# A change to a kernel

A Trainium2 kernel in Tile. Each change is traced through the code before it is run; then its result is given, and at the end why.

## The inputs

From the reference program:

~~~python
kernel_name = 'mk_adj_preln_d2_adj_512_cc55c8'
def setup_inputs(seed: int = 0):
    np.random.seed(seed)
    _w = jnp.asarray
    def _rec_inputs():
        import jax
        import jax.numpy as jnp
        _gk = jax.random.key(seed)
        x = -0.001547 + 1.001 * jax.random.normal(jax.random.fold_in(_gk, 1), (128, 128, 512), jnp.float32)
        _w = (1.0 + jnp.arange(128, dtype=jnp.float32)) ** -0.5
        _w = _w / _w.mean()
        _pij = jnp.clip(0.03125 * _w[:, None] * _w[None, :], 0.0, 1.0)
        _a = jax.random.uniform(jax.random.fold_in(_gk, 2), (128, 128)) < _pij
        _a = jnp.logical_or(_a, jnp.swapaxes(_a, -1, -2))
        _a = jnp.logical_or(_a, jnp.eye(128, dtype=bool))
        _af = _a.astype(jnp.float32)
        _af = _af * jax.random.uniform(jax.random.fold_in(_gk, 3), (128, 128), jnp.float32, 0.05, 0.237401)
        adj = _af
        return x, adj
    x, adj = _rec_inputs()
    def _L0_gnn_setup():
        import jax, jax.numpy as jnp
        import numpy as np
        key = jax.random.key(seed)
        k1, k2, k3, k4 = jax.random.split(key, 4)
        B, D, N = (4, 128, 512)
        scale = 1.0 / np.sqrt(2 * D)
        x = jax.random.normal(k1, (B, D, N), dtype=jnp.float32)
        W1 = jax.random.normal(k2, (D, D), dtype=jnp.float32) * scale
        W2 = jax.random.normal(k3, (D, D), dtype=jnp.float32) * scale
        b = jax.random.normal(k4, (D,), dtype=jnp.float32) * scale
        return {'x': x, 'W1': W1, 'W2': W2, 'b': b}
    _L0_gnn_all = _L0_gnn_setup()
    _L0_gnn_in = {k: v for k, v in _L0_gnn_all.items() if k in ('b', )}
    del _L0_gnn_all
    def _L1_gnn_setup():
        import jax, jax.numpy as jnp
        import numpy as np
        B, N, D = (4, 2048, 512)
        H, HD = (8, 64)
        key = jax.random.key(seed)
        ks = jax.random.split(key, 6)
        x = jax.random.normal(ks[0], (B, N, D), dtype=jnp.float32)
        adj = (jax.random.uniform(ks[1], (N, N)) < 0.1).astype(jnp.float32)
        adj = jnp.maximum(adj, jnp.eye(N, dtype=jnp.float32))
        s = 0.02
        Wq = jax.random.normal(ks[2], (D, H * HD), dtype=jnp.float32) * s
        Wk = jax.random.normal(ks[3], (D, H * HD), dtype=jnp.float32) * s
        Wv = jax.random.normal(ks[4], (D, H * HD), dtype=jnp.float32) * s
        bq = jnp.zeros((H * HD,), dtype=jnp.float32)
        bk = jnp.zeros((H * HD,), dtype=jnp.float32)
        bv = jnp.zeros((H * HD,), dtype=jnp.float32)
        return {'x': x, 'adj': adj, 'Wq': Wq, 'bq': bq, 'Wk': Wk, 'bk': bk, 'Wv': Wv, 'bv': bv}
    _L1_gnn_all = _L1_gnn_setup()
    _L1_gnn_in = {k: v for k, v in _L1_gnn_all.items() if k in ('Wq', 'bq', 'Wk', 'bk', 'Wv', 'bv', )}
    del _L1_gnn_all
    return {
        "x": x,
        "adj": adj,
        "L0_gnn_b": _L0_gnn_in["b"],
        "L1_gnn_Wq": _L1_gnn_in["Wq"],
        "L1_gnn_bq": _L1_gnn_in["bq"],
        "L1_gnn_Wk": _L1_gnn_in["Wk"],
        "L1_gnn_bk": _L1_gnn_in["bk"],
        "L1_gnn_Wv": _L1_gnn_in["Wv"],
        "L1_gnn_bv": _L1_gnn_in["bv"],
    }
~~~

## The kernel

This version passes the check below.

~~~python
from contextlib import ExitStack
import concourse.bass as bass
import concourse.tile as tile
from concourse import mybir
from concourse.masks import make_identity
from concourse._compat import with_exitstack
F32 = mybir.dt.float32
I32 = mybir.dt.int32
AF = mybir.ActivationFunctionType
ALU = mybir.AluOpType
AX = mybir.AxisListType
PSUM = bass.MemoryType.PSUM
P = 128
G = 4
H, HD = 8, 64
HE = HD + 1
NC = 4
Q = 32
NQ = P // Q
EPS = 1e-5
SUM_LO, SUM_HI = 1e-25, 1e25
def general(ctx, tc, x, b0_sb, bq_sb, bk_sb, bv_sb, W, adj_sb, adjT, ident, mhalf, out):
    nc = tc.nc
    B, D, N = x.shape
    sb = ctx.enter_context(tc.tile_pool(name="gen", bufs=1))
    ps = ctx.enter_context(tc.tile_pool(name="gen_ps", bufs=1, space=PSUM))
    mask = sb.tile([P, D], F32, name="g_mask")
    nc.vector.tensor_scalar(mask, adj_sb, 0.0, -1e9, op0=ALU.is_equal, op1=ALU.mult)
    mask_h = mask.unsqueeze(1).to_broadcast([P, H, D])
    with tc.For_i(0, B) as b:
        xt = sb.tile([P, N], F32, name="g_x")
        nc.sync.dma_start(xt, x[bass.ds(b, 1)].rearrange("b p n -> p (b n)"))
        st = sb.tile([P, 6], F32, name="g_st")
        mv = sb.tile([P, 2], F32, name="g_mv")
        nc.vector.bn_stats(st, xt)
        nc.vector.bn_aggr(mv, st)
        ve = sb.tile([P, 1], F32, name="g_ve")
        nc.vector.tensor_scalar_add(ve, mv[:, 1:2], EPS)
        rstd = sb.tile([P, 1], F32, name="g_rstd")
        nc.gpsimd.tensor_tensor(rstd, ve, mhalf, op=ALU.pow)
        hn = sb.tile([P, N], F32, name="g_hn")
        nc.vector.tensor_scalar(hn, xt, mv[:, 0:1], 0.0, op0=ALU.subtract, op1=ALU.max)
        nc.scalar.activation(hn, hn, AF.Copy, scale=rstd)
        ph = ps.tile([P, NC, D], F32, name="g_ph")
        for c in range(NC):
            nc.tensor.transpose(ph[:, c, :], hn[:, c * P : (c + 1) * P], ident)
        hT = sb.tile([P, NC, D], F32, name="g_hT")
        nc.scalar.copy(hT, ph)
        pa = ps.tile([P, N], F32, name="g_pa")
        nc.tensor.matmul(pa, adjT, hn, start=True, stop=True)
        amax = sb.tile([P, 1], F32, name="g_amax")
        nc.vector.reduce_max(amax, pa, axis=AX.X)
        c_sb = sb.tile([P, 1], F32, name="g_c")
        nc.vector.tensor_scalar(c_sb, amax, b0_sb, 0.0, op0=ALU.add, op1=ALU.max)
        qkT = []
        for name, bias, scale in (("q", bq_sb, HD ** -0.5), ("k", bk_sb, 1.0)):
            t = sb.tile([P, NC, D], F32, name=f"g_{name}T")
            for f in range(NC):
                pp = ps.tile([P, D], F32, name="g_pp")
                for c in range(NC):
                    nc.tensor.matmul(
                        pp, W[name][:, c, f * P : (f + 1) * P], hT[:, c, :],
                        start=(c == 0), stop=(c == NC - 1),
                    )
                nc.vector.tensor_scalar(
                    t[:, f, :], pp, bias[:, f : f + 1], scale, op0=ALU.add, op1=ALU.mult
                )
            qkT.append(t)
        pv = ps.tile([P, N], F32, name="g_pa")
        for c in range(NC):
            nc.tensor.matmul(
                pv, hT[:, c, :], W["v"][:, c, :], start=(c == 0), stop=(c == NC - 1)
            )
        v = sb.tile([P, N], F32, name="g_v")
        nc.vector.tensor_add(v, pv, bv_sb)
        psc = ps.tile([P, 2, NC, D], F32, name="g_psc")
        for f in range(NC):
            for j in range(2):
                r = slice(j * HD, (j + 1) * HD)
                nc.tensor.matmul(
                    psc[:, j, f, :], qkT[0][r, f, :], qkT[1][r, f, :], start=True, stop=True
                )
        w = sb.tile([P, H, D], F32, name="g_w")
        nc.vector.tensor_tensor(
            w, psc.rearrange("p j f d -> p (j f) d"), mask_h, op=ALU.add
        )
        nmax = sb.tile([P, H], F32, name="g_nmax")
        nc.vector.tensor_reduce(nmax, w, axis=AX.X, op=ALU.max, negate=True)
        ssum = sb.tile([P, H], F32, name="g_ssum")
        for h in range(H):
            nc.scalar.activation(
                w[:, h, :], w[:, h, :], AF.Exp, bias=nmax[:, h : h + 1],
                accum_out=ssum[:, h : h + 1],
            )
        rs = sb.tile([P, 2, NC], F32, name="g_rs")
        nc.vector.reciprocal(rs.rearrange("p j f -> p (j f)"), ssum)
        wT = sb.tile([P, H, D], F32, name="g_wT")
        for half in range(2):
            pw = ps.tile([P, NC, D], F32, name="g_ph")
            for f in range(NC):
                nc.tensor.transpose(pw[:, f, :], w[:, half * NC + f, :], ident)
            nc.vector.tensor_copy(wT[:, half * NC : (half + 1) * NC, :], pw)
        pav = ps.tile([P, NC, 2, HD], F32, name="g_pav")
        for j in range(2):
            for f in range(NC):
                h = 2 * f + j
                nc.tensor.matmul(
                    pav[:, f, j, :], wT[:, j * NC + f, :], v[:, h * HD : (h + 1) * HD],
                    start=True, stop=True,
                )
        o = sb.tile([P, NC, 2, HD], F32, name="g_o")
        nc.vector.tensor_tensor(
            o, pav,
            rs.rearrange("p j f -> p f j").unsqueeze(3).to_broadcast([P, NC, 2, HD]),
            op=ALU.mult,
        )
        y = sb.tile([P, N], F32, name="g_y")
        nc.vector.scalar_tensor_tensor(
            y, xt, c_sb, o.rearrange("p f j d -> p (f j d)"), op0=ALU.add, op1=ALU.add
        )
        nc.sync.dma_start(out[bass.ds(b, 1)].rearrange("b p n -> p (b n)"), y)
@with_exitstack
def tile_adj_preln_d2(
    ctx: ExitStack,
    tc: tile.TileContext,
    x: bass.AP,
    adj: bass.AP,
    b0: bass.AP,
    wq: bass.AP,
    bq: bass.AP,
    wk: bass.AP,
    bk: bass.AP,
    wv: bass.AP,
    bv: bass.AP,
    out: bass.AP,
):
    nc = tc.nc
    B, D, N = x.shape
    NG = B // G
    T = G * D
    HT2 = T // 2
    const = ctx.enter_context(tc.tile_pool(name="const", bufs=1))
    adj_sb = const.tile([P, D], F32, name="adj_sb")
    W = {n: const.tile([P, NC, N], F32, name=f"w{n}_sb") for n in "qkv"}
    WS = {n: const.tile([P, 4, 2, N // 2], F32, name=f"s{n}_sb") for n in "qkv"}
    b0_sb = const.tile([P, 1], F32, name="b0_sb")
    bq_sb = const.tile([P, NC], F32, name="bq_sb")
    bk_sb = const.tile([P, NC], F32, name="bk_sb")
    bv_sb = const.tile([P, N], F32, name="bv_sb")
    ident = const.tile([P, P], F32, name="ident")
    mhalf = const.tile([P, 1], F32, name="mhalf")
    adjT = const.tile([P, D], F32, name="adjT")
    live = const.tile([P, D], F32, name="live")
    RS = const.tile([P, B, H], F32, name="RS")
    ones = const.tile([P, 1], F32, name="ones")
    flag = const.tile([1, 1], I32, name="flag")
    V = const.tile([P, G, H, HE], F32, name="v")
    def fast(ctx):
        xpool = ctx.enter_context(tc.tile_pool(name="xpool", bufs=7))
        proj = ctx.enter_context(tc.tile_pool(name="proj", bufs=2))
        one = ctx.enter_context(tc.tile_pool(name="one", bufs=1))
        work = ctx.enter_context(tc.tile_pool(name="work", bufs=4))
        tmp = ctx.enter_context(tc.tile_pool(name="tmp", bufs=2))
        stat = ctx.enter_context(tc.tile_pool(name="stat", bufs=6))
        ps = ctx.enter_context(tc.tile_pool(name="ps", bufs=1, space=PSUM))
        CNT, w_of, O = [], {}, {}
        X, HN, TB, HT, HB, QT, KT, C, AMAX, WA, RSTD, NMR, PR = ({} for _ in range(13))
        def bank(k):
            return ps.tile([P, 512], F32, name=f"bk{k}")
        def x_of(b):
            return X[b // 2][:, b % 2, :]
        def load(p):
            X[p] = xpool.tile([P, 2, N], F32, name="xp")
            nc.sync.dma_start(X[p], x[2 * p : 2 * p + 2].rearrange("b p n -> p b n"))
        def load_w(eng, name, h):
            src = dict(q=wq, k=wk, v=wv)[name]
            eng.dma_start(
                W[name][:, 2 * h : 2 * h + 2, :],
                src[2 * h * P : (2 * h + 2) * P].rearrange("(c p) f -> p c f", p=P),
            )
        nc.vector.memset(mhalf, -0.5)
        nc.scalar.dma_start(adj_sb, adj)
        for p in range(2):
            X[p] = xpool.tile([P, 2, N], F32, name="xp")
        for i in range(G):
            (nc.scalar if i > 0 else nc.sync).dma_start(x_of(i), x[i])
        load_w(nc.sync, "q", 0)
        load_w(nc.sync, "q", 1)
        nc.scalar.activation(live[:, 0:1], mhalf, AF.Copy)
        for name in "kv":
            load_w(nc.sync, name, 0)
            load_w(nc.scalar, name, 1)
        nc.gpsimd.dma_start(b0_sb, b0.rearrange("(p o) -> p o", o=1))
        nc.gpsimd.dma_start(bq_sb, bq.rearrange("(c p) -> p c", p=P), allow_slow_non_contiguous=True)
        nc.gpsimd.dma_start(bk_sb, bk.rearrange("(c p) -> p c", p=P), allow_slow_non_contiguous=True)
        nc.gpsimd.dma_start(bv_sb, bv.rearrange("(o f) -> o f", o=1).to_broadcast([P, N]))
        for p in range(2, 5):
            load(p)
        make_identity(nc, ident)
        nc.gpsimd.memset(ones, 1.0)
        nc.gpsimd.memset(V[:, :, :, HD:HE], 1.0)
        pt = bank(0)
        nc.tensor.transpose(pt[:, :D], adj_sb, ident)
        nc.scalar.copy(adjT, pt[:, :D])
        live_h = live.unsqueeze(1).to_broadcast([P, NC, D])
        def norm(m):
            g, i = divmod(m, G)
            if i == 0:
                HT[g] = proj.tile([P, G, NC, D], F32, name="hT")
                AMAX[g] = stat.tile([P, G], F32, name="amax")
                C[g] = stat.tile([P, G], F32, name="c")
            HN[m] = work.tile([P, N], F32, name="hn")
            st = stat.tile([P, 6], F32, name="st")
            mv = stat.tile([P, 2], F32, name="mv")
            nc.vector.bn_stats(st, x_of(m))
            nc.vector.bn_aggr(mv, st)
            ve = stat.tile([P, 1], F32, name="ve")
            nc.vector.tensor_scalar_add(ve, mv[:, 1:2], EPS)
            rstd = RSTD[m] = stat.tile([P, 1], F32, name="rstd")
            nc.gpsimd.tensor_tensor(rstd, ve, mhalf, op=ALU.pow)
            nmr = NMR[m] = stat.tile([P, 1], F32, name="nmr")
            nc.gpsimd.tensor_scalar(nmr, mv[:, 0:1], rstd, -1.0, op0=ALU.mult, op1=ALU.mult)
        def norm_end(m):
            nc.scalar.activation(HN[m], x_of(m), AF.Relu, scale=RSTD[m], bias=NMR[m])
            if m >= G:
                add_bv(m)
        def add_bv(m):
            x_m = x_of(m)
            nc.gpsimd.tensor_tensor(x_m, x_m, bv_sb, op=ALU.add)
        def blocks(m):
            g, i = divmod(m, G)
            if i % 2 == 0:
                TB[g] = proj.tile([P, NQ, 2, NC, Q], F32, name="tb")
            nc.vector.transpose(
                TB[g][:, :, i % 2], HN[m].rearrange("p (c q n) -> p q c n", c=NC, q=NQ)
            )
        def move(m):
            g, i = divmod(m, G)
            if i % 2 == 1:
                for a in range(NQ):
                    for q in range(NQ):
                        nc.sync.dma_start(
                            HT[g][q * Q : (q + 1) * Q, i - 1 : i + 1, :, a * Q : (a + 1) * Q],
                            TB[g][a * Q : (a + 1) * Q, q],
                        )
        def transposes(m):
            g, i = divmod(m, G)
            ph = bank(3 + i % 2).rearrange("p (c d) -> p c d", c=NC)
            for c in range(NC):
                nc.tensor.transpose(ph[:, c], HN[m][:, c * P : (c + 1) * P], ident)
            nc.scalar.copy(HT[g][:, i], ph)
        def adjacency(m):
            g, i = divmod(m, G)
            pa = bank(5 + i % 2)
            nc.tensor.matmul(pa, adjT, HN[m], start=True, stop=True)
            nc.vector.reduce_max(AMAX[g][:, i : i + 1], pa, axis=AX.X)
            if i == G - 1:
                nc.vector.tensor_scalar(C[g], AMAX[g], b0_sb, 0.0, op0=ALU.add, op1=ALU.max)
        def h_quarters(g):
            t = HT[g]
            hs = proj.tile([P, 4, 2, 2, D], F32, name="hs")
            HB[g] = dict(
                b11=t[:, 0:2, 0:2], b12=t[:, 2:4, 0:2], b21=t[:, 0:2, 2:4], b22=t[:, 2:4, 2:4],
                **{f"t{k + 1}": hs[:, k] for k in range(4)},
            )
        def h_sum(g, k):
            o, a, b = ("t1 b12 b11", "t2 b22 t1", "t3 b22 b12", "t4 b21 t2")[k].split()
            if k == 0:
                h_quarters(g)
            nc.vector.tensor_sub(HB[g][o], HB[g][a], HB[g][b])
        def weight_sum(eng, n, k):
            if k == 0:
                w = W[n]
                WA[n] = dict(
                    a11=w[:, 0:2, 0:HT2], a21=w[:, 0:2, HT2:N],
                    a12=w[:, 2:4, 0:HT2], a22=w[:, 2:4, HT2:N],
                    **{f"s{j + 1}": WS[n][:, j] for j in range(4)},
                )
            o, a, op, b = ("s1 a21 + a22", "s2 s1 - a11", "s3 a11 - a21", "s4 a12 - s2")[k].split()
            eng.tensor_tensor(
                WA[n][o], WA[n][a], WA[n][b], op=ALU.add if op == "+" else ALU.subtract
            )
        def weight_sums(eng, n):
            for k in range(4):
                weight_sum(eng, n, k)
        class Products:
            def __init__(self, g, n):
                self.g, self.n = g, n
                if n == "q":
                    QT[g] = one.tile([P, NC, T], F32, name="qT")
                elif n == "k":
                    KT[g] = one.tile([P, NC, T], F32, name="kT")
            def dst(self, f, t):
                if self.n == "v":
                    return V[:, 2 * t : 2 * t + 2, 4 * f : 4 * f + 4, 0:HD]
                o = (QT if self.n == "q" else KT)[self.g]
                return o[:, 2 * f : 2 * f + 2, t * HT2 : (t + 1) * HT2]
            def view(self, ap):
                return ap.rearrange("p r (h d) -> p r h d", d=HD) if self.n == "v" else ap
            def mm(self, bank, a, b, first=False):
                a, b = WA[self.n][a], HB[self.g][b]
                for r in range(2):
                    for c in range(2):
                        if self.n == "v":
                            lhs, rhs = b[:, r, c], a[:, c]
                        else:
                            lhs, rhs = a[:, c, r * P : (r + 1) * P], b[:, :, c]
                        nc.tensor.matmul(
                            bank[:, r, :], lhs, rhs,
                            start=first and r == 0 and c == 0, stop=r == 1 and c == 1,
                            skip_group_check=True,
                        )
            def bank(self, k):
                return bank(k).rearrange("p (r n) -> p r n", r=2)
            def biased(self, out, bank, f):
                if self.n == "v":
                    nc.scalar.copy(out, self.view(bank))
                    return
                bias = bq_sb if self.n == "q" else bk_sb
                for r in range(2):
                    nc.scalar.activation(
                        out[:, r], bank[:, r], AF.Identity,
                        bias=bias[:, 2 * f + r : 2 * f + r + 1],
                    )
            def add(self, out, bank, more):
                nc.vector.tensor_tensor(out, self.view(bank), self.view(more), op=ALU.add)
            def p1(self):
                self.a = self.bank(0)
                self.mm(self.a, "a11", "b11", True)
                self.pf = [tmp.tile([P, 2, HT2], F32, name="p1a")]
                if self.n == "v":
                    nc.scalar.copy(self.pf[0], self.a)
                    self.pf.append(self.pf[0])
                else:
                    self.pf.append(tmp.tile([P, 2, HT2], F32, name="p1b"))
                    for f in range(2):
                        self.biased(self.pf[f], self.a, f)
            def p6(self):
                self.b = self.bank(1)
                self.mm(self.b, "s2", "t2", True)
                self.u2 = tmp.tile([P, 2, HT2], F32, name="u2")
                nc.vector.tensor_tensor(self.u2, self.b, self.pf[0], op=ALU.add)
            def p2(self):
                self.mm(self.a, "a12", "b21")
                self.biased(self.dst(0, 0), self.a, 0)
            def p7(self):
                self.mm(self.b, "s3", "t3")
                self.u3 = tmp.tile([P, 2, HT2], F32, name="u3", bufs=1)
                nc.vector.tensor_tensor(self.u3, self.b, self.pf[1], op=ALU.add)
            def p5(self):
                self.c = self.bank(2)
                self.mm(self.c, "s1", "t1", True)
                self.add(self.dst(1, 1), self.c, self.u3)
            def p4(self):
                self.mm(self.b, "a22", "t4")
                self.add(self.dst(1, 0), self.b, self.pf[1])
            def p3(self):
                self.mm(self.c, "s4", "b22")
                self.add(self.dst(0, 1), self.c, self.u2)
        def plain_q(t, f):
            if t == 0 and f == 0:
                QT[0] = one.tile([P, NC, T], F32, name="qT")
            h = HT[0][:, 2 * t : 2 * t + 2]
            pq = bank(2 * t + f).rearrange("p (r n) -> p r n", r=2)
            for r in range(2):
                for c in range(NC):
                    nc.tensor.matmul(
                        pq[:, r, :], W["q"][:, c, (2 * f + r) * P : (2 * f + r + 1) * P],
                        h[:, :, c], start=r == 0 and c == 0, stop=r == 1 and c == NC - 1,
                        skip_group_check=True,
                    )
            for r in range(2):
                k = 2 * f + r
                nc.scalar.activation(
                    QT[0][:, k, t * HT2 : (t + 1) * HT2], pq[:, r], AF.Identity,
                    bias=bq_sb[:, k : k + 1],
                )
        def spare_tile():
            t = proj.tile([P, NQ, 2, NC, Q], F32, name="tb")
            return t.rearrange("p a i c r -> p (a i c r)")
        def scores(g):
            for i in range(G):
                psc = [bank(2 * i + j).rearrange("p (f d) -> p f d", f=NC) for j in range(2)]
                for f in range(NC):
                    for j in range(2):
                        r = slice(j * HD, (j + 1) * HD)
                        nc.tensor.matmul(
                            psc[j][:, f, :],
                            KT[g][r, f, i * D : (i + 1) * D],
                            QT[g][r, f, i * D : (i + 1) * D],
                            start=True, stop=True,
                        )
                w = w_of[g * G + i] = work.tile([P, 2, NC, D], F32, name="w")
                for j in range(2):
                    nc.scalar.activation(w[:, j], psc[j], AF.Exp, scale=HD ** -0.5)
        def mask(eng, b, j):
            w = w_of[b]
            eng.tensor_tensor(w[:, j], w[:, j], live_h, op=ALU.mult)
        def apply(g, n_last=G):
            o = O[g] = one.tile([P, G, N], F32, name="o")
            parts = []
            for i in range(G):
                b = g * G + i
                w = w_of.pop(b)
                if i % n_last == 0:
                    last = bank(7 if i == 0 else 0)
                main = bank(3 + i)
                for h in range(H):
                    pav, c = (main, h * HE) if h < H - 1 else (last, i % n_last * HE)
                    for k in range(2):
                        r = slice(k * HD, (k + 1) * HD)
                        nc.tensor.matmul(
                            pav[r, c : c + HE], w[:, h % 2, h // 2, r], V[:, i, h, :],
                            start=True, stop=True,
                        )
                parts.append((
                    main[:, 0 : 7 * HE].rearrange("p (h e) -> p h e", e=HE),
                    RS[:, b, 0:7],
                    o[:, i, 0 : 7 * HD].rearrange("p (h d) -> p h d", d=HD),
                ))
                if i % n_last == n_last - 1:
                    i0 = i + 1 - n_last
                    parts.append((
                        last[:, 0 : n_last * HE].rearrange("p (i e) -> p i e", e=HE),
                        RS[:, b + 1 - n_last : b + 1, 7],
                        o[:, i0 : i + 1, 7 * HD : N],
                    ))
            for po, rs, oo in parts:
                nc.vector.reciprocal(rs, po[:, :, HD])
                nc.vector.tensor_tensor(
                    oo, po[:, :, 0:HD],
                    rs.unsqueeze(2).to_broadcast([P, rs.shape[1], HD]), op=ALU.mult,
                )
        def residual(b, eng=nc.vector):
            g, i = divmod(b, G)
            y = O[g][:, i]
            x_b, c_b = x_of(b), C[g][:, i : i + 1]
            if eng is nc.vector:
                eng.scalar_tensor_tensor(y, x_b, c_b, y, op0=ALU.add, op1=ALU.add)
            else:
                nc.scalar.activation(x_b, x_b, AF.Identity, bias=c_b)
                eng.tensor_tensor(y, x_b, y, op=ALU.add)
            nc.sync.dma_start(out[b], y)
        def count(b0, b1):
            r = RS[:, b0:b1].rearrange("p b h -> p (b h)")
            ok = (spare_tile() if b0 == 0 else live)[:, 0 : (b1 - b0) * H]
            cnt = const.tile([P, 1], F32, name=f"cnt{len(CNT)}")
            CNT.append(cnt)
            nc.vector.tensor_single_scalar(ok, r, SUM_LO, op=ALU.is_ge)
            nc.vector.scalar_tensor_tensor(
                ok, r, SUM_HI, ok, op0=ALU.is_le, op1=ALU.mult, accum_out=cnt
            )
        def next_norms(m):
            return {
                1: [(norm, m)], 2: [(norm_end, m), (norm, m + 1)], 4: [(norm_end, m + 1)],
                6: [(blocks, m)], 7: [(blocks, m + 1), (move, m + 1)],
                8: [(adjacency, m)], 9: [(norm, m + 2)],
                10: [(adjacency, m + 1), (norm_end, m + 2)],
                11: [(norm, m + 3)], 12: [(norm_end, m + 3)], 13: [(blocks, m + 2)],
                14: [(blocks, m + 3), (move, m + 3)],
                17: [(adjacency, m + 2)], 19: [(adjacency, m + 3)],
            }
        with tc.manual_schedule():
            for m in range(G):
                norm(m)
                norm_end(m)
                if m in (1, 2):
                    transposes(m - 1)
            nc.vector.tensor_single_scalar(live, adjT, 0.0, op=ALU.not_equal)
            for m in (2, 3):
                adjacency(m - 2)
                transposes(m)
            adjacency(2)
            adjacency(3)
            weight_sums(nc.gpsimd, "v")
            plain_q(0, 0)
            plain_q(0, 1)
            weight_sums(nc.vector, "k")
            for k in range(4):
                h_sum(0, k)
            norm(G)
            norm_end(G)
            norm(G + 1)
            norm_end(G + 1)
            plain_q(1, 0)
            blocks(G)
            blocks(G + 1)
            move(G + 1)
            plain_q(1, 1)
            k = Products(0, "k")
            more = {
                0: [(adjacency, G), (norm, G + 2), (norm_end, G + 2)],
                1: [(norm, G + 3), (norm_end, G + 3), (blocks, G + 2)],
                2: [(adjacency, G + 1)], 3: [(blocks, G + 3), (move, G + 3)],
                4: [(adjacency, G + 2)], 5: [(adjacency, G + 3)],
            }
            for s, p in enumerate((k.p1, k.p6, k.p2, k.p7, k.p5, k.p4, k.p3)):
                p()
                for f, m in more.get(s, ()):
                    f(m)
            weight_sums(nc.gpsimd, "q")
            for m in range(G):
                add_bv(m)
            for g in range(NG):
                b = g * G
                if g > 0:
                    apply(g - 1)
                scores(g)
                v = Products(g, "v")
                if g + 1 < NG:
                    q, k = [Products(g + 1, n) for n in "qk"]
                    part = (
                        v.p1, v.p6, v.p2, v.p7, v.p5, v.p4, q.p1, v.p3, q.p6, q.p2, q.p7, q.p5,
                        q.p4, k.p1, q.p3, k.p6, k.p2, k.p7, k.p5, k.p4, k.p3,
                    )
                else:
                    part = (v.p1, v.p6, v.p2, v.p7, v.p5, v.p4, v.p3)
                todo = {s: [] for s in range(len(part))}
                def add(s, *what):
                    todo[s].append(what)
                if g + 1 < NG:
                    if g > 0:
                        for i in range(G):
                            residual(b - G + i)
                    for k in range(4):
                        add((0, 3, 5, 8)[k] if g > 0 or k == 3 else 3 + k, h_sum, g + 1, k)
                    if g + 2 < NG:
                        for s, l in next_norms(b + 2 * G).items():
                            for what in l:
                                add(s, *what)
                    else:
                        add(4, count, 0, b)
                    for k, s in enumerate(range(12, 20)):
                        add(s, mask, nc.gpsimd, b + k // 2, k % 2)
                    if g + 2 < NG:
                        add(0, load, 2 * g + 5)
                    if g + 3 < NG:
                        add(10, load, 2 * g + 6)
                else:
                    for k, s in enumerate((0, 0, 0, 1, 2, 2, 3, 4)):
                        add(s, mask, nc.vector, b + k // 2, k % 2)
                    for i, s in enumerate((0, 1, 2, 3)):
                        add(s, residual, b - G + i)
                for s, p in enumerate(part):
                    p()
                    for f, *args in todo[s]:
                        f(*args)
            g = NG - 1
            apply(g, 2)
            count(B - 2 * G, B)
            for i in range(G):
                residual(g * G + i, nc.gpsimd if i < 2 else nc.vector)
            pc = bank(1)
            for k in range(2):
                nc.tensor.matmul(pc[0:1, 0:1], CNT[k], ones, start=k == 0, stop=k == 1)
            nc.scalar.copy(flag, pc[0:1, 0:1])
    with ExitStack() as c:
        fast(c)
    n_ok = nc.values_load(flag[0:1, 0:1])
    with tc.If(n_ok != B * D * H):
        with ExitStack() as c:
            general(c, tc, x, b0_sb, bq_sb, bk_sb, bv_sb, W, adj_sb, adjT, ident, mhalf, out)
_INS = [
    "x", "adj", "L0_gnn_b", "L1_gnn_Wq", "L1_gnn_bq", "L1_gnn_Wk", "L1_gnn_bk",
    "L1_gnn_Wv", "L1_gnn_bv",
]
_OUTS = [((128, 128, 512), "float32")]
def kernel(**inputs):
    import numpy as _np
    import concourse.bacc as _bacc
    import concourse.tile as _tile
    from concourse import mybir as _mybir
    from concourse.bass_utils import run_bass_kernel_spmd as _run
    nc = _bacc.Bacc("TRN2", target_bir_lowering=False, num_devices=1)
    arrays, args = {}, []
    for name in _INS:
        a = _np.ascontiguousarray(inputs[name])
        arrays[f"in_{name}_dram"] = a
        args.append(nc.dram_tensor(f"in_{name}_dram", a.shape, _mybir.dt.from_np(a.dtype), kind="ExternalInput").ap())
    for i, (shape, dtype) in enumerate(_OUTS):
        dt = _mybir.dt.from_np(_np.dtype(dtype))
        args.append(nc.dram_tensor(f"out_{i}_dram", shape, dt, kind="ExternalOutput").ap())
    with _tile.TileContext(nc) as tc:
        tile_adj_preln_d2(tc, *args)
    r = _run(nc, [arrays], core_ids=[0])
    got = tuple(r.results[0][f"out_{i}_dram"] for i in range(len(_OUTS)))
    return got[0]
~~~

## The check

Each version is built for the chip and then run in the instruction-level simulator with its race detector on. The run must end, and the outputs must be finite and agree with the reference within bounds. A version can fail by a data race, a semaphore race, a deadlock, NaN or inf, wrong values, a read of memory that it has not written, or a refusal by the build. The simulator fills memory that was never written with NaN and refuses most reads of bytes that still belong to an earlier tile. Tile gives a tile its slot at its first write; tiles of one tag take their slots in the order in which the code first writes them, while other ready work may be reordered; a deadlock over slots is found when the kernel is built.

## Change 1, to the kernel above

~~~diff
--- before.py
+++ after.py
@@ -143,6 +143,7 @@
     adj_sb = const.tile([P, D], F32, name="adj_sb")
     W = {n: const.tile([P, NC, N], F32, name=f"w{n}_sb") for n in "qkv"}
     WS = {n: const.tile([P, 4, 2, N // 2], F32, name=f"s{n}_sb") for n in "qkv"}
+    WB = {n: const.tile([P, 2, 4, P], F32, name=f"ss{n}_sb") for n in "qkv"}
     b0_sb = const.tile([P, 1], F32, name="b0_sb")
     bq_sb = const.tile([P, NC], F32, name="bq_sb")
     bk_sb = const.tile([P, NC], F32, name="bk_sb")
@@ -164,7 +165,7 @@
         stat = ctx.enter_context(tc.tile_pool(name="stat", bufs=6))
         ps = ctx.enter_context(tc.tile_pool(name="ps", bufs=1, space=PSUM))
         CNT, w_of, O = [], {}, {}
-        X, HN, TB, HT, HB, QT, KT, C, AMAX, WA, RSTD, NMR, PR = ({} for _ in range(13))
+        X, HN, TB, HT, HB, H2, QT, KT, C, AMAX, WA, RSTD, NMR, PR = ({} for _ in range(14))
         def bank(k):
             return ps.tile([P, 512], F32, name=f"bk{k}")
         def x_of(b):
@@ -209,7 +210,7 @@
                 HT[g] = proj.tile([P, G, NC, D], F32, name="hT")
                 AMAX[g] = stat.tile([P, G], F32, name="amax")
                 C[g] = stat.tile([P, G], F32, name="c")
-            HN[m] = work.tile([P, N], F32, name="hn")
+            HN[m] = work.tile([P, N], F32, name="hn", bufs=3)
             st = stat.tile([P, 6], F32, name="st")
             mv = stat.tile([P, 2], F32, name="mv")
             nc.vector.bn_stats(st, x_of(m))
@@ -251,7 +252,7 @@
             nc.scalar.copy(HT[g][:, i], ph)
         def adjacency(m):
             g, i = divmod(m, G)
-            pa = bank(5 + i % 2)
+            pa = bank(7)
             nc.tensor.matmul(pa, adjT, HN[m], start=True, stop=True)
             nc.vector.reduce_max(AMAX[g][:, i : i + 1], pa, axis=AX.X)
             if i == G - 1:
@@ -268,6 +269,24 @@
             if k == 0:
                 h_quarters(g)
             nc.vector.tensor_sub(HB[g][o], HB[g][a], HB[g][b])
+        def h_blocks(g, k):
+            if k == 0:
+                H2[g] = one.tile([P, 2, 4, D], F32, name="h2")
+            b, t = HB[g]["t4 b22".split()[k]].rearrange("p t c d -> p c t d"), H2[g][:, k]
+            nc.vector.tensor_sub(t[:, 0:2], b[:, :, 1], b[:, 0])
+            nc.vector.tensor_sub(t[:, 2], b[:, 1, 1], t[:, 0])
+            nc.vector.tensor_sub(t[:, 3], b[:, 1, 0], t[:, 2])
+        def weight_blocks(eng, n):
+            for k in range(2):
+                a = WA[n]["a22 s4".split()[k]].rearrange("p c (o f) -> p o c f", o=2)
+                s = WB[n][:, k]
+                for o, x, op, y in (
+                    (s[:, 0], a[:, 1, 0], ALU.add, a[:, 1, 1]),
+                    (s[:, 2], s[:, 0], ALU.subtract, a[:, 0, 0]),
+                    (s[:, 1], a[:, 0, 0], ALU.subtract, a[:, 1, 0]),
+                    (s[:, 3], a[:, 0, 1], ALU.subtract, s[:, 2]),
+                ):
+                    eng.tensor_tensor(o, x, y, op=op)
         def weight_sum(eng, n, k):
             if k == 0:
                 w = W[n]
@@ -286,6 +305,7 @@
         class Products:
             def __init__(self, g, n):
                 self.g, self.n = g, n
+                self.k0 = 3 if n == "q" else 0
                 if n == "q":
                     QT[g] = one.tile([P, NC, T], F32, name="qT")
                 elif n == "k":
@@ -311,7 +331,7 @@
                             skip_group_check=True,
                         )
             def bank(self, k):
-                return bank(k).rearrange("p (r n) -> p r n", r=2)
+                return bank(self.k0 + k).rearrange("p (r n) -> p r n", r=2)
             def biased(self, out, bank, f):
                 if self.n == "v":
                     nc.scalar.copy(out, self.view(bank))
@@ -327,19 +347,18 @@
             def p1(self):
                 self.a = self.bank(0)
                 self.mm(self.a, "a11", "b11", True)
-                self.pf = [tmp.tile([P, 2, HT2], F32, name="p1a")]
+                self.u = tmp.tile([P, 2, 2, HT2], F32, name="u")
                 if self.n == "v":
+                    self.pf = [self.u[:, 0]] * 2
                     nc.scalar.copy(self.pf[0], self.a)
-                    self.pf.append(self.pf[0])
                 else:
-                    self.pf.append(tmp.tile([P, 2, HT2], F32, name="p1b"))
+                    self.pf = [tmp.tile([P, 2, HT2], F32, name="p1a", bufs=1), self.u[:, 0]]
                     for f in range(2):
                         self.biased(self.pf[f], self.a, f)
             def p6(self):
                 self.b = self.bank(1)
                 self.mm(self.b, "s2", "t2", True)
-                self.u2 = tmp.tile([P, 2, HT2], F32, name="u2")
-                nc.vector.tensor_tensor(self.u2, self.b, self.pf[0], op=ALU.add)
+                nc.vector.tensor_tensor(self.u[:, 1], self.b, self.pf[0], op=ALU.add)
             def p2(self):
                 self.mm(self.a, "a12", "b21")
                 self.biased(self.dst(0, 0), self.a, 0)
@@ -351,12 +370,58 @@
                 self.c = self.bank(2)
                 self.mm(self.c, "s1", "t1", True)
                 self.add(self.dst(1, 1), self.c, self.u3)
+            def p43(self):
+                a = [WA[self.n][k].rearrange("p c (o f) -> p o c f", o=2) for k in ("a22", "s4")]
+                b = [HB[self.g][k].rearrange("p t c d -> p c t d") for k in ("t4", "b22")]
+                s, t = WB[self.n], H2[self.g]
+                scr = bank(6).rearrange("p (m k d) -> p m k d", m=2, k=2)
+                def blk(x):
+                    if self.n == "v":
+                        return x.rearrange("p t (o d) -> p o t d", o=2)
+                    return x.rearrange("p o (t d) -> p o t d", t=2)
+                def mm(out, w, h, start=False):
+                    lhs, rhs = (h, w) if self.n == "v" else (w, h)
+                    nc.tensor.matmul(
+                        out, lhs, rhs, start=start, stop=True, skip_group_check=True
+                    )
+                bc = [blk(self.b), blk(self.c)]
+                u = self.u.rearrange(
+                    "p k t (o d) -> p k o t d" if self.n == "v" else "p k o (t d) -> p k o t d",
+                    d=D,
+                )
+                def m1(k):
+                    mm(scr[:, 0, k], a[k][:, 0, 0], b[k][:, 0, 0], start=k == 0)
+                def m2(k):
+                    mm(bc[k][:, 0, 0], a[k][:, 0, 1], b[k][:, 1, 0])
+                def m3(k):
+                    mm(bc[k][:, 0, 1], s[:, k, 3], b[k][:, 1, 1])
+                def m4(k):
+                    mm(bc[k][:, 1, 0], a[k][:, 1, 1], t[:, k, 3])
+                def m5(k):
+                    mm(scr[:, 1, k], s[:, k, 0], t[:, k, 0])
+                def m6(k):
+                    mm(scr[:, 0, k], s[:, k, 2], t[:, k, 2])
+                def m7(k):
+                    mm(scr[:, 0, k], s[:, k, 1], t[:, k, 1])
+                def more(to, what):
+                    nc.vector.tensor_tensor(to, to, what, op=ALU.add)
+                m1(0), m1(1), m5(0), m5(1)
+                more(u[:, :, 0, 0], scr[:, 0])
+                m2(0), m3(0), m6(0), m6(1)
+                more(u[:, :, 0, 1], scr[:, 0])
+                m4(0), m2(1), m3(1), m4(1), m7(0), m7(1)
+                for o in range(2):
+                    more(u[:, :, o, 1], scr[:, 1])
+                for t_ in range(2):
+                    more(u[:, :, 1, t_], scr[:, 0])
+                self.add(self.dst(1, 0), self.b, self.u[:, 0])
+                self.add(self.dst(0, 1), self.c, self.u[:, 1])
             def p4(self):
                 self.mm(self.b, "a22", "t4")
                 self.add(self.dst(1, 0), self.b, self.pf[1])
             def p3(self):
                 self.mm(self.c, "s4", "b22")
-                self.add(self.dst(0, 1), self.c, self.u2)
+                self.add(self.dst(0, 1), self.c, self.u[:, 1])
         def plain_q(t, f):
             if t == 0 and f == 0:
                 QT[0] = one.tile([P, NC, T], F32, name="qT")
@@ -452,13 +517,12 @@
             )
         def next_norms(m):
             return {
-                1: [(norm, m)], 2: [(norm_end, m), (norm, m + 1)], 4: [(norm_end, m + 1)],
-                6: [(blocks, m)], 7: [(blocks, m + 1), (move, m + 1)],
-                8: [(adjacency, m)], 9: [(norm, m + 2)],
-                10: [(adjacency, m + 1), (norm_end, m + 2)],
-                11: [(norm, m + 3)], 12: [(norm_end, m + 3)], 13: [(blocks, m + 2)],
-                14: [(blocks, m + 3), (move, m + 3)],
-                17: [(adjacency, m + 2)], 19: [(adjacency, m + 3)],
+                1: [(norm, m)], 2: [(norm_end, m)],
+                6: [(norm, m + 1)], 7: [(norm_end, m + 1)], 8: [(blocks, m), (adjacency, m)],
+                9: [(norm, m + 2)],
+                12: [(blocks, m + 1), (move, m + 1), (norm_end, m + 2), (adjacency, m + 1)],
+                13: [(norm, m + 3)], 14: [(norm_end, m + 3), (adjacency, m + 2), (blocks, m + 2)],
+                15: [(blocks, m + 3), (move, m + 3)], 16: [(adjacency, m + 3)],
             }
         with tc.manual_schedule():
             for m in range(G):
@@ -466,10 +530,12 @@
                 norm_end(m)
                 if m in (1, 2):
                     transposes(m - 1)
+                if m == 2:
+                    adjacency(0)
             nc.vector.tensor_single_scalar(live, adjT, 0.0, op=ALU.not_equal)
-            for m in (2, 3):
-                adjacency(m - 2)
-                transposes(m)
+            transposes(2)
+            adjacency(1)
+            transposes(3)
             adjacency(2)
             adjacency(3)
             weight_sums(nc.gpsimd, "v")
@@ -498,48 +564,50 @@
                 p()
                 for f, m in more.get(s, ()):
                     f(m)
+            weight_blocks(nc.gpsimd, "v")
             weight_sums(nc.gpsimd, "q")
+            weight_blocks(nc.gpsimd, "q")
             for m in range(G):
                 add_bv(m)
+            weight_blocks(nc.gpsimd, "k")
             for g in range(NG):
                 b = g * G
                 if g > 0:
                     apply(g - 1)
                 scores(g)
-                v = Products(g, "v")
-                if g + 1 < NG:
-                    q, k = [Products(g + 1, n) for n in "qk"]
-                    part = (
-                        v.p1, v.p6, v.p2, v.p7, v.p5, v.p4, q.p1, v.p3, q.p6, q.p2, q.p7, q.p5,
-                        q.p4, k.p1, q.p3, k.p6, k.p2, k.p7, k.p5, k.p4, k.p3,
-                    )
-                else:
-                    part = (v.p1, v.p6, v.p2, v.p7, v.p5, v.p4, v.p3)
+                part = []
+                for p in [Products(g, "v")] + [Products(g + 1, n) for n in "qk" if g + 1 < NG]:
+                    part += p.p1, p.p6, p.p2, p.p7, p.p5, p.p43
                 todo = {s: [] for s in range(len(part))}
                 def add(s, *what):
                     todo[s].append(what)
+                if g == 0:
+                    for k in range(2):
+                        h_blocks(0, k)
                 if g + 1 < NG:
                     if g > 0:
                         for i in range(G):
                             residual(b - G + i)
-                    for k in range(4):
-                        add((0, 3, 5, 8)[k] if g > 0 or k == 3 else 3 + k, h_sum, g + 1, k)
+                    for k, s in enumerate((0 if g else 3, 2 if g else 3, 3, 7)):
+                        add(s, h_sum, g + 1, k)
+                    for k, s in enumerate((8, 9)):
+                        add(s, h_blocks, g + 1, k)
                     if g + 2 < NG:
                         for s, l in next_norms(b + 2 * G).items():
                             for what in l:
                                 add(s, *what)
                     else:
-                        add(4, count, 0, b)
-                    for k, s in enumerate(range(12, 20)):
+                        add(6, count, 0, b)
+                    for k, s in enumerate((9, 10, 11, 12, 13, 14, 15, 16)):
                         add(s, mask, nc.gpsimd, b + k // 2, k % 2)
                     if g + 2 < NG:
                         add(0, load, 2 * g + 5)
                     if g + 3 < NG:
-                        add(10, load, 2 * g + 6)
+                        add(8, load, 2 * g + 6)
                 else:
-                    for k, s in enumerate((0, 0, 0, 1, 2, 2, 3, 4)):
+                    for k, s in enumerate((0, 0, 0, 1, 2, 2, 3, 3)):
                         add(s, mask, nc.vector, b + k // 2, k % 2)
-                    for i, s in enumerate((0, 1, 2, 3)):
+                    for i, s in enumerate((0, 1, 2, 5)):
                         add(s, residual, b - G + i)
                 for s, p in enumerate(part):
                     p()
~~~

### Trace

1. The hunks in order.
- `WB`: three const tiles `[P, 2, 4, P]`.
- `H2` dictionary added.
- `hn` drops to `bufs=3`.
- `adjacency` moves from banks 5/6 to bank 7.
- `h_blocks` and `weight_blocks` are new.
- `Products` gets `k0`, so q uses banks 3, 4, 5 and v, k use 0, 1, 2.
- `p1a` becomes `bufs=1`; `p1b` and `u2` become halves of `u` (`[P,2,2,256]`, two slots).
- `p43` is new and uses bank 6 as scratch.
- `next_norms`, the startup order, the part list (18 steps, or 6 in the last group) and the todo steps change.

2. Space in SBUF, bytes per partition, tiles padded to 32.
- Const: W 24576, WS 24576, WB 12288, bv 2048, four `[P,128]` tiles (adj, ident, adjT, live) 2048, RS 4096, V 8320, eight small tiles 256. Sum 78208.
- xpool: 7 × 4096 = 28672.
- proj: 2 × (8192 + 4096 + 8192) = 40960.
- one: 3 × 8192 + 4096 (h2) = 28672.
- work: 3 × 2048 + 4 × 4096 = 22528.
- tmp: u 8192, p1a 2048, u3 2048 = 12288.
- stat: 7 × 32 × 6 = 1344.

The total is 212672. The Trainium skill gives 224 KiB less 16 KiB of descriptor scratch, which is 212992. It fits with at most 320 bytes left. Small constants kept by the builder, if any, are not printed, so a little doubt stays. `general` opens only after the pools of `fast` close.

3. Does `hn` with three slots lock up? HN[m] is first written in `norm_end(m)`, so it is enough that all uses of HN[m-3] stand earlier in the code.
- Startup: `norm_end(3)` needs HN[0]. `transposes(0)` ran at m=1, and the new `if m == 2: adjacency(0)` stands before it.
- HN[4] needs `transposes(1)` and `adjacency(1)`, both earlier. HN[5] needs graph 2, HN[6] graph 3, both finished.
- HN[7] needs `blocks(4)` and `adjacency(4)`; the latter is at s=0, `norm_end(7)` at s=1.
- Steady state: `norm_end(m+3)` at 14 needs graph m, whose `blocks` and `adjacency` are at 8. `norm_end(m)` at 2, `m+1` at 7 and `m+2` at 12 need graphs of the previous group, whose last use is step 16.

No slot waits on later code.

4. Bank tags, one slot each. Products now run one after another: v on 0, 1, 2 (steps 0–5), q on 3, 4, 5 (6–11), k on 0, 1, 2 (12–17). Each bank's last read is in its own `p2` or `p43`, before the next owner's first matmul. Bank 6 is taken only inside each `p43` and read out there; bank 7 holds one adjacency at a time, read at once by `reduce_max`. `apply` and `scores` take banks 3–7 and 0–7 between iterations. Lifetimes of one tag never cross.

5. Accumulation bits in bank 6. `m1(0)` has `start=k == 0`, so it clears the whole bank over all four quadrants (M=128). `m1(1)`, `m5(0)`, `m5(1)` have no start and touch other 128-column blocks: the bits there are clear, so they overwrite stale data. `m6` and `m7` then add onto `scr[:, 0]`. The Trainium skill on PSUM states exactly this per-column rule, and TensorE completes matmuls in program order. In banks b and c, p6/p7 and p5 set every bit, so `m2`, `m3`, `m4` add.

Could the Vector reads of scratch meet `m6` in the same bank? They use one tile, and Tile orders two engines on one bank.

6. The algebra. `weight_blocks`, with a as [o, c]: s0 = A21+A22, s2 = s0−A11, s1 = A11−A21, s3 = A12−s2. `h_blocks`, with b as [c, t]: `b[:, :, 1]` is (B12, B22) and `b[:, 0]` is (B11, B12), so t0 = B12−B11, t1 = B22−B12; t2 = B22−t0, t3 = B21−t2.

Products: m1=A11B11, m2=A12B21, m3=s3B22, m4=A22t3, m5=s0t0, m6=s2t2, m7=s1t1.
- C11: m1 in u, m2 in the bank.
- C12: m1+m6, then m5 in the o loop, m3 in the bank.
- C21: m1+m6+m7 in the t_ loop, m4 in the bank.
- C22: m5 and m1+m6+m7, all in u.

These are the right four blocks. In time, the first `more` is written before `m6` and the second before `m7`, so each reads the intended partial sum.

7. Outer sums. k=0 pairs a22 with t4, bank b and `u[:, 0]` = P1 (with bias f=1 for q, k). k=1 pairs s4 with b22, bank c and `u[:, 1]`, which `p6` filled with P6+P1 before `p7` adds to b. `p7` reads `pf[1]` before `p43` changes it. For v, both `pf` entries are `u[:, 0]`, last read as P1 in `p7`. The old `p4`/`p3` for `Products(0,"k")` read `pf[1]` and `self.u[:, 1]`, both written.

8. Shapes. For v, `blk` splits `p t (o d)` and `mm` swaps h and w, giving out [node, feature]; the u view uses the same order. For q and k it is `p o (t d)`. Scratch 2·2·128 = 512 fp32, one bank. Every `more` has `[P,2,128]` operands with one PSUM input, legal on VectorE. `weight_blocks` on GpSimd touches only SBUF.

9. Who writes before the first read? `weight_blocks("v")`, `("q")`, `("k")` each follow their `weight_sums` and stand before the first `p43`. `h_blocks(0, k)` follows `h_sum(0, *)`. For g+1: t2 is made at step 2 or 3 and q.p6 is step 7; t3 at 3 against q.p7 at 9; t1 at 0 or 3; t4 at 7 against `h_blocks` at 8. H2[g+1] is complete at 9, read at 11. H2 has one slot: H2[g] is last read in v.p43 at step 5, before step 8 rewrites it.

10. Other slots.
- HT[g+2] is first written by `move` at 12, after HT[g]'s last reader at 5.
- TB[g] is replaced at step 14, after its `move` at 12.
- `u` and `p1a` end within their product.
- QT[g+1] is first written at q.p2, after `scores(g)`.
- `load(2g+6)` at 8 reuses X[2g−1], whose residuals stand before the steps; it is read as X[2(g+1)+4] next iteration.
- `count(0, b)` at 6 needs RS below b, done by `apply(g-1)`; 960 columns fit 1024.
- Last group: keys 0–5 exist, masks end at 3, the last residual at 5, before `apply` writes O.

11. Weighing. No fault was found in order, slots, bits or sums. One more fp32 Winograd level costs some rounding, which should be small beside the bounds, though these are not printed. The riskiest access is the unstarted write of `m1(1)` and `m5` into bank 6, closed by `start=k == 0` on `m1(0)`. The remaining doubt is the margin of at most 320 bytes. The forecast is a pass.

Verdict before the run: it passes the check (chance of passing: 84 in 100).

### Result

The version passed the check. It also gave the right result on a Trainium2 chip.

## Why change 1 passed

A near version deadlocked:

~~~text
DeadlockException: Deadlock detected!
Tile bv_sb_67 (needed by I-436, InstTensorTensor from kernel.py::289) is waiting for a slot of tag 'bv_sb' (without tag= or offset=, a tile's tag is its name) of pool 'const' (bufs=1); all of that tag's slots are held by bv_sb_71.
If the tiles on a line above must be live at the same time, raise bufs= for their tag or give some of them another tag.
  line 649, in kernel: with _tile.TileContext(nc) as tc:
~~~

From that version to this one:

~~~diff
--- before.py
+++ after.py
@@ -144,5 +144,5 @@
     W = {n: const.tile([P, NC, N], F32, name=f"w{n}_sb") for n in "qkv"}
     WS = {n: const.tile([P, 4, 2, N // 2], F32, name=f"s{n}_sb") for n in "qkv"}
-    WB = {n: const.tile([P, 2, 4, P], F32, name=f"b{n}_sb") for n in "qkv"}
+    WB = {n: const.tile([P, 2, 4, P], F32, name=f"ss{n}_sb") for n in "qkv"}
     b0_sb = const.tile([P, 1], F32, name="b0_sb")
     bq_sb = const.tile([P, NC], F32, name="bq_sb")
@@ -531,8 +531,10 @@
                 if m in (1, 2):
                     transposes(m - 1)
+                if m == 2:
+                    adjacency(0)
             nc.vector.tensor_single_scalar(live, adjT, 0.0, op=ALU.not_equal)
-            for m in (2, 3):
-                adjacency(m - 2)
-                transposes(m)
+            transposes(2)
+            adjacency(1)
+            transposes(3)
             adjacency(2)
             adjacency(3)
@@ -587,5 +589,5 @@
                         for i in range(G):
                             residual(b - G + i)
-                    for k, s in enumerate((0, 2, 3, 7)):
+                    for k, s in enumerate((0 if g else 3, 2 if g else 3, 3, 7)):
                         add(s, h_sum, g + 1, k)
                     for k, s in enumerate((8, 9)):
~~~

What decides it is the name given to the new const tiles. A tile without `tag=` or `offset=` takes its name as its tag, and tiles of one tag share `bufs` slots; the message says the first, and `const` has `bufs=1`. Here `name=f"ss{n}_sb"` gives `ssq_sb`, `ssk_sb`, `ssv_sb`, which match neither the biases nor `WS`, whose names are `sq_sb`, `sk_sb`, `sv_sb`. Each tile so keeps a slot of its own.

The near version wrote `name=f"b{n}_sb"`, so `WB["v"]` became a second `bv_sb` in the pool. The creation order `WB` q, k, v, then `b0_sb`, `bq_sb`, `bk_sb`, `bv_sb` agrees with the message: `bv_sb_67` is likely `WB["v"]` and `bv_sb_71` the bias. The bias gets its slot first, by the early `nc.gpsimd.dma_start(bv_sb, ...)`. I-436, a TensorTensor, is likely the first write in `weight_blocks(nc.gpsimd, "v")`. It waits for the bias's slot, while `add_bv` and `general` still read the bias later in the code. `bq_sb` and `bk_sb` collide in the same way; the message names only `bv_sb`. The build stopped, so no program of the near version reached a chip.

With the names apart, the banks, the sums and the other slots hold as the trace shows.

The trace in hindsight. No step tested the new names against the tags already in `const`; step 1 says only "three const tiles `[P, 2, 4, P]`", so the closest risk stayed open. Steps 5 and 6 rightly close the scratch bank and the algebra.

Step 7 is false in "last read as P1 in `p7`": for v, `more(u[:, :, 0, 0], scr[:, 0])` in `p43` and the later `more` calls still read P1 out of `u[:, 0]`, which is what carries it into the sum.

The total of 212672 recounts correctly, with at most 320 bytes left. The pass settles the doubt over that margin, and over rounding for this check. Step 11's word on rounding was a guess, since the bounds are not printed.

To carry over. When a change adds tiles to a pool with `bufs=1`, expand each f-string name and compare it with every tag already in that pool: a match with a tile that is still read later can stop the build in a slot deadlock.
